# A change to a kernel

A Trainium2 kernel in raw Bass for eight cores. Each change is traced through the code before it is run; then its result is given, and at the end why.

## The inputs

The reference program's inputs, by name, type and shape, before any split over the cores:

~~~text
L0_attn_x: float32 [16, 512, 128]
L0_attn_ig_w: float32 [8, 16, 16]
L0_attn_ig_b: float32 [8, 16]
L0_attn_ag_w: float32 [8, 16, 16]
L0_attn_ag_b: float32 [8, 16]
L0_attn_a_param: float32 [128]
L0_ffn_wqkv: float32 [2, 128, 1536]
L0_ffn_q_scale: float32 [2, 64]
L0_ffn_k_scale: float32 [2, 64]
L0_ffn_wo: float32 [2, 512, 128]
L0_ffn_ln_g: float32 [2, 128]
L0_ffn_ln_b: float32 [2, 128]
L0_ffn_w1: float32 [2, 128, 682]
L0_ffn_b1: float32 [2, 682]
L0_ffn_w2: float32 [2, 341, 128]
L0_ffn_b2: float32 [2, 128]
~~~

## The kernel

This version passes the check below. Parts that the changes do not touch are left out, as marked.

~~~python
from contextlib import ExitStack
from itertools import count
import numpy as np
import concourse.bass as bass
from concourse import mybir
F32 = mybir.dt.float32
BF16 = mybir.dt.bfloat16
F32R = mybir.dt.float32r
ALU = mybir.AluOpType
ACT = mybir.ActivationFunctionType
AX = mybir.AxisListType
P = 128
CORES = 8
ALL_SEQS, TOKENS, DIM = 16, 512, 128
SEQS = ALL_SEQS // CORES
TPS = TOKENS // P
HEADS, DH, WINDOW = 8, 64, 64
INNER = HEADS * DH
# ... lines 19 to 22 left out
NCH = len(CHUNKS)
HALF = DIM // 2
WIDE = SEQS * P
# ... lines 26 to 31 left out
UNIT, PAIR, BETWEEN, NORMS, ONCE = range(5)
PE_AT = {
    UNIT: dict(qk=(-0.274, -0.244), values=(-0.012, 0.656), turn_q=(0.857, 0.963), turn_k=(0.987, 0.97),
               scores=(1.513, 1.032), probs_0=(2.031, 1.77), probs_1=(2.297, 1.851), times_v0=(2.388, 2.002),
# ... lines 36 to 40 left out
ACT_AT = {
# ... lines 42 to 44 left out
    BETWEEN: dict(copy_x=4.813, gate_tanh=5.581, decays=6.055, multiplier=6.58, prefixes=6.733),
    NORMS: dict(copy_y0=8.8),
# ... lines 47 to 65 stand in the diff
    PAIR: dict(store=17.01),
    BETWEEN: dict(),
    NORMS: dict(),
# ... lines 69 to 74 stand in the diff
MASKED = 1e25
HIGHEST = 3.0e38
C_IDENT, C_MASK, C_ROPE = 0, P, 3 * P
# ... lines 78 to 91 left out
    first = np.concatenate([np.concatenate([own, np.full_like(prev, MASKED)], 1), odd_rows], 0)
    other = np.concatenate([np.concatenate([own, prev], 1), odd_rows], 0)
    c[:, C_MASK:C_MASK + P], c[:, C_MASK + P:C_MASK + 2 * P] = first, other
    half = np.arange(0, DH, 2, dtype=np.float32)
    inv = (np.float32(1.0) / np.float32(10000.0) ** (half / np.float32(DH))).astype(np.float32)
# ... lines 97 to 99 left out
    scale = base[None, :] ** ((pos - TOKENS // 2) / float(WINDOW // 2))[:, None]
# ... lines 101 to 110 left out
        self.n, self.par = n, n % 2
        self.m, self.seq = divmod(n, SEQS)
# ... lines 113 to 116 left out
        self.m, self.n, self.par = m, SEQS * m, m % 2
# ... lines 118 to 120 left out
        self.cols = slice(P * self.tile, P * (self.tile + 1))
        self.cols_up = slice(P * self.tile + 1, P * (self.tile + 1) + 1)
        self.last = self.layer == LAYERS - 1
        self.begun = (self.call + 1) * TPS + self.tile
        self.ended = self.call * TPS + self.tile
        self.next = m + 1 if self.tile < TPS - 1 else m
# ... lines 127 to 138 left out
        for stage, after in when[UNIT].items():
            steps.append((start(u.n) + (after[u.par] if isinstance(after, tuple) else after), u.n, stage, u))
    return [(stage, u) for _, _, stage, u in sorted(steps, key=lambda step: step[:3])]
def due(value):
    return max(value, 0)
def build(nc, x_in, wqkv_in, wo_in, w1_in, w2_in, gate_in, small_in, consts, out):
    with ExitStack() as ctx:
        def sb(name, shape, dt=F32):
            return ctx.enter_context(nc.sbuf_tensor(name, shape, dt))
        def sem(name):
            return ctx.enter_context(nc.semaphore(name))
# ... lines 150 to 163 left out
        ones_bf = sb("ones_bf", [P, P], BF16)
        scratch = sb("scratch", [P, 8])
# ... lines 166 to 168 left out
        xs = sb("xs", [P, SEQS, TPS, DIM])
        Y = sb("Y", [P, SEQS, TOKENS + 1])
        Ym = sb("Ym", [P, SEQS, TOKENS + 1])
        hT = sb("hT", [P, 2, SEQS, P], F32R)
        hT_lo = sb("hT_lo", [P, 2, SEQS, P], F32R)
        sq = sb("sq", [P, 2 * INNER])
        rot = sb("rot", [P, 2, 2 * INNER])
        rsin = sb("rsin", [P, 2, 2 * INNER])
# ... lines 177 to 184 stand in the diff
        KT = sb("KT", [P, 4, SEQS, TPS, P])
        Vb = sb("Vb", [P, SEQS, TPS, HEADS, DH + 1])
        Va = sb("Va", [P, SEQS, TPS, HEADS, DH + 1])
        S = sb("S", [P, 2, 2, 4, P])
        mn = sb("mn", [P, 2, 8])
        PT = sb("PT", [P, 2, 2, 4, P])
        rinv = sb("rinv", [P, 2, 8])
        O = sb("O", [P, 2, HEADS, DH])
        OT = sb("OT", [P, 2, 4, SEQS, P])
        st6 = sb("st6", [P, SEQS, 6])
# ... lines 195 to 198 left out
        nb = sb("nb", [P, SEQS, DIM])
        mT = sb("mT", [P, 2, WIDE])
        gl = sb("gl", [P, 2, NCH, WIDE])
        gT = sb("gT", [P, 2, NCH, WIDE])
        yst = sb("yst", [P, 2 * TPS, SEQS, 6])
        ymv = sb("ymv", [P, 2 * TPS, SEQS, 2])
        yrs = sb("yrs", [P, 2 * TPS, SEQS])
        yn = sb("yn", [P, SEQS, DIM])
        xst = sb("xst", [P, TPS, SEQS, 6])
        xmv = sb("xmv", [P, TPS, SEQS, 2])
        xrs = sb("xrs", [P, TPS, SEQS])
        xn = sb("xn", [P, SEQS, DIM])
        R_n = sb("R_n", [P, WIDE])
        R_gate = sb("R_gate", [P, 2, WIDE])
        R_m = sb("R_m", [P, WIDE])
# ... lines 214 to 219 left out
        R_h = sb("R_h", [P, SEQS, P])
        ident = cst[:, C_IDENT:C_IDENT + P]
        twins = [ctx.enter_context(nc.psum_tensor(f"banks{2 * n}{2 * n + 1}", [P, 2, 512], F32)) for n in range(4)]
        banks = [twins[n // 2][:, n % 2] for n in range(8)]
# ... lines 224 to 228 left out
        set_p, set_d, set_b1, set_z, set_y = sem("set_p"), sem("set_d"), sem("set_b1"), sem("set_z"), sem("set_y")
        set_hi, set_lo, set_lo_v, set_lo_next = sem("set_hi"), sem("set_lo"), sem("set_lo_v"), sem("set_lo_next")
        set_rope, set_rope_2, set_rope_next, set_gb = (
            sem("set_rope"), sem("set_rope_2"), sem("set_rope_next"), sem("set_gb"))
        set_w1, set_dec = sem("set_w1"), sem("set_dec")
        pe_qk, pe_v, pe_qT, pe_kT = sem("pe_qk"), sem("pe_v"), sem("pe_qT"), sem("pe_kT")
# ... lines 235 to 241 stand in the diff
        dv_xst, dv_xag = sem("dv_xst"), sem("dv_xag")
        dv_gx, dv_G, dv_L = sem("dv_gx"), sem("dv_G"), sem("dv_L")
        dv_w, dv_S, dv_h, dv_x2 = sem("dv_w"), sem("dv_S"), sem("dv_h"), sem("dv_x2")
        dv_yst, dv_yag = sem("dv_yst"), sem("dv_yag")
        ac_hi, ac_sq, ac_ln, ac_rt, ac_rn, ac_v = (
            sem("ac_hi"), sem("ac_sq"), sem("ac_ln"), sem("ac_rt"), sem("ac_rn"), sem("ac_v"))
        ac_qT, ac_kT, ac_P, ac_OT = sem("ac_qT"), sem("ac_kT"), sem("ac_P"), sem("ac_OT")
        ac_nb, ac_mT, ac_gl = sem("ac_nb"), sem("ac_mT"), sem("ac_gl")
        ac_xT, ac_gate, ac_a, ac_m = sem("ac_xT"), sem("ac_gate"), sem("ac_a"), sem("ac_m")
# ... lines 251 to 270 stand in the diff
            return pair_cols.rearrange("p (s n) -> p s n", s=SEQS)
        block = ctx.enter_context(nc.Block())
# ... lines 273 to 277 left out
        def _(sp):
            def load_tile(t):
                sp.dma_start(xs[:, :, t, :], x_t[:, :, t, :]).then_inc(load_x[t], 16)
            def load_part(n):
                cols = slice(INNER * n, INNER * (n + 1))
# ... lines 283 to 318 left out
            stages = dict(move_values=move_values, store=store)
# ... lines 320 to 325 left out
        def _(pe):
# ... lines 327 to 329 left out
            def times_wqkv(o, u, n):
                cols = slice(INNER * n, INNER * (n + 1))
                hi, lo = hT[:, u.m % 2, u.seq], hT_lo[:, u.m % 2, u.seq]
                pe.matmul(o, hi, wqkv_hi[:, u.layer, cols], start=True, stop=False)
                pe.matmul(o, lo, wqkv_hi[:, u.layer, cols], start=False, stop=False)
# ... lines 335 to 347 stand in the diff
                times_wqkv(banks[bank], u, 2).then_inc(pe_v, 1)
                read[bank] = (ac_v, u.n + 1)
            def turn(bank, chunks, done, reader):
                pe.wait_ge(*free(bank))
                for c, chunk in enumerate(chunks):
                    m = pe.transpose(banks[bank][:, P * c:P * (c + 1)], chunk, ident)
                m.then_inc(done, 1)
# ... lines 355 to 389 stand in the diff
                    pe.wait_ge(moved[u.seq][u.tile], moves_done(u.tile, passes))
                    if u.tile > 0:
                        pe.wait_ge(moved[u.seq][u.tile - 1], moves_done(u.tile - 1, passes))
# ... lines 393 to 398 left out
                m.then_inc(pe_O, 1)
                read[bank] = (dv_O, u.n + 1)
# ... lines 401 to 409 stand in the diff
                for c in range(4):
                    m = pe.matmul(banks[bank][:, 0:WIDE], wo[:, p.layer, c, :], OT[:, p.par, c],
                                  start=(c == 0), stop=(c == 3))
                m.then_inc(pe_wo, 1)
# ... lines 414 to 428 stand in the diff
                                      w1[:, p.layer, HID * n + first:HID * n + first + rows], mT[:, p.par, :],
                                      start=True, stop=True)
                    m.then_inc(pe_h, 1)
                    read[bank] = (dv_gg, NCH * p.m + c + 1)
# ... lines 433 to 439 stand in the diff
                        rows = rows_down(c)
                        pe.wait_ge(dv_gg, NCH * p.m + c + 1)
                        m = pe.matmul(banks[bank][:, 0:WIDE], w2[0:rows, p.layer, c, :], gT[0:rows, p.par, c, :],
                                      start=(c == 0), stop=(c == NCH - 1))
                else:
                    for s in range(SEQS):
                        o = banks[bank][:, P * s:P * (s + 1)]
                        for c in range(NCH):
                            rows = rows_down(c)
# ... lines 449 to 452 left out
                        pe.matmul(o[:, 0:HALF], Ym[:, s, p.cols], cst[:, 0:HALF], start=False, stop=False)
                        m = pe.matmul(o[:, HALF:P], Ym[HALF:P, s, p.cols_up], cst[HALF:P, HALF:P], start=False, stop=True)
# ... lines 455 to 461 stand in the diff
                for l in range(LAYERS):
                    for n in range(2):
                        for c, (first, rows) in enumerate(CHUNKS):
                            col = (l * 2 + n) * NCH + c
                            m = pe.matmul(banks[bank][0:rows, 2 * col:2 * col + 1],
                                          w1[:, l, HID * n + first:HID * n + first + rows],
                                          small[:, S_LNB + l:S_LNB + l + 1], start=True, stop=True)
# ... lines 469 to 478 stand in the diff
                    m = pe.matmul(banks[bank][:, WIDE * n:WIDE * (n + 1)], gate_w[:, n, :], R_n[:], start=True, stop=True)
                m.then_inc(pe_gate, 1)
# ... lines 481 to 491 stand in the diff
                          out_proj=out_proj, norm_T=norm_T, bias_of_w1=bias_of_w1, x_T=x_T, gates=gates, back=back,
                          y0_T=y0_T)
# ... lines 494 to 496 left out
        def _(act):
            def copy(out_, in_):
                return act.activation(out_, in_, ACT.Copy)
# ... lines 500 to 504 left out
            def hi(p):
                if p.layer == 0:
                    act.wait_ge(ac_y0, p.call * TPS + p.tile + 1)
                else:
                    act.wait_ge(dv_y, p.m - TPS + 1)
                act.wait_ge(pe_v, due(SEQS * (p.m - 1)))
# ... lines 511 to 579 stand in the diff
                act.wait_ge(dv_gx, p.ended)
# ... lines 581 to 587 stand in the diff
                act.wait_ge(ac_gate, p.ended + 1)
                act.wait_ge(set_dec, 1)
                act.wait_ge(po_nx, p.ended)
# ... lines 591 to 597 stand in the diff
                act.wait_ge(dv_L, p.ended + 1)
                act.wait_ge(dv_w, p.ended)
                tables(LOG_EXP)
                act.activation(R_rec[:], R_L[:].rearrange("p s n -> p (s n)"), ACT.Exp, scale=-1.0)
                act.wait_ge(dv_h, p.ended)
                act.activation(R_pc[:], R_L[:], ACT.Exp).then_inc(ac_pc, 1)
            def copy_y0(p):
                act.wait_ge(pe_y0, p.begun + 1)
                act.wait_ge(set_y, 1)
                if p.call >= 0:
# ... lines 608 to 614 stand in the diff
                act.wait_ge(load_w[n], 16)
                copy(wqkv_hi[:, 0, cols], w_in[:, cols]).then_inc(set_hi, 1)
            def round_next(p):
                act.wait_ge(load_wn, 16)
                copy(wqkv_hi[:, 1], w_in[:]).then_inc(set_hi, 1)
# ... lines 620 to 629 left out
            stages = dict(hi=hi, squares=squares, values=values, norms=norms, copy_q=copy_q, copy_k=copy_k,
# ... lines 631 to 638 left out
        def _(pool):
# ... lines 640 to 651 left out
            def lo(p):
                pool.wait_ge(ac_hi, p.m + 1)
                pool.tensor_tensor(hT_lo[:, p.par], Y[:, :, p.cols], hT[:, p.par], ALU.subtract).then_inc(po_lo, 1)
            def rotate(u, n):
                pool.wait_ge(dv_rope, 2 * u.n + 1 + n)
                heads = slice(HEADS * n, HEADS * (n + 1))
# ... lines 658 to 665 stand in the diff
                                   ALU.mult).then_inc(po_k, 1)
            def less(u, half):
                pool.wait_ge(dv_mn, 2 * u.n + 1 + half)
                s4 = S[:, u.par, half]
                least = mn[:, u.par, 4 * half:4 * half + 4].unsqueeze(2).broadcast_to([P, 4, P])
                pool.tensor_tensor(s4, s4, least, ALU.subtract).then_inc(po_S, 1)
            def inverse_std(p):
                pool.wait_ge(dv_ag, p.m + 1)
                pool.tensor_scalar(mv[:, :, 1], mv[:, :, 1], EPS, None, ALU.add).then_inc(po_ve, 1)
                pool.wait_ge(ac_nb, p.m)
                pool.tensor_scalar(nm[:], mv[:, :, 0], -1.0, None, ALU.mult)
                pool.wait_ge(po_ve, p.m + 1)
# ... lines 678 to 705 stand in the diff
                pool.tensor_tensor(R_gx[:], R_gx[:], R_m[:], ALU.mult).then_inc(po_nx, 1)
            def rope_1(p):
                pool.wait_ge(load_c, LOADS_C)
                pool.wait_ge(load_r, LOADS_R)
                v, scale = rope_and_scale(1, slice(0, TPS))
                pool.tensor_tensor(v, v, scale, ALU.mult).then_inc(set_rope_next, 1)
            def rope_rest(p):
                pool.wait_ge(load_c, LOADS_C)
                pool.wait_ge(load_r, LOADS_R)
                v, scale = rope_and_scale(0, slice(1, TPS))
                pool.tensor_tensor(v, v, scale, ALU.mult).then_inc(set_rope_2, 1)
            def rest_part(n):
                cols = slice(INNER * n, INNER * (n + 1))
# ... lines 719 to 727 stand in the diff
        @block.vector
        def _(dve):
# ... lines 730 to 734 left out
            dve.memset(Y[:, :, 0:1], 0.0).then_inc(set_y, 1)
            def rope_of(u, n):
                dve.wait_ge((pe_qT, pe_kT)[n], due(u.n - 1))
# ... lines 738 to 768 stand in the diff
                mask = cst[:, C_MASK + (0 if u.tile == 0 else P):][:, 0:P]
# ... lines 770 to 799 stand in the diff
                dve.wait_ge(pe_mid, p.m + 1)
# ... lines 801 to 807 stand in the diff
                dve.wait_ge(po_nb, p.m)
                settle(dve)
# ... lines 810 to 812 left out
            def gated(p):
                for c, (_, rows) in enumerate(CHUNKS):
# ... lines 815 to 826 stand in the diff
                                                 op1=ALU.add)
                else:
                    dve.wait_ge(po_lo, p.next + 1)
# ... lines 830 to 832 left out
            def rest_wv(p):
                cols = slice(2 * INNER, 3 * INNER)
# ... lines 835 to 837 left out
            def rope_0(p):
                dve.wait_ge(load_c, LOADS_C)
                dve.wait_ge(load_r0, 16)
                v, scale = rope_and_scale(0, slice(0, 1))
                dve.tensor_tensor(v, v, scale, ALU.mult).then_inc(set_rope, 1)
            def rest_next(p):
                dve.wait_ge(set_hi, 4)
                dve.tensor_tensor(wqkv_lo[:, 1], w_in[:], wqkv_hi[:, 1], ALU.subtract).then_inc(set_lo_next, 1)
# ... lines 846 to 852 stand in the diff
                for l in range(LAYERS):
                    m = dve.tensor_scalar(w1[:, l], w1[:, l], small[:, S_LNG + l:S_LNG + l + 1], None, ALU.mult)
# ... lines 855 to 885 left out
            def x_stats(p):
                dve.wait_ge(dv_y, p.m + 1)
                stats(xst[:, p.ended], p, dv_xst)
            def x_aggr(p):
                dve.wait_ge(dv_xst, p.ended + 1)
                aggregate(xmv[:, p.ended], xst[:, p.ended], dv_xag)
            def scan(to, of, add, first, done):
                for s in range(SEQS):
# ... lines 894 to 899 stand in the diff
                scan(R_G[:, :, p.cols_up], R_gate[:, 1, :], one_col, lambda s: R_G[:, s, before:before + 1], dv_G)
            def floor(p):
                dve.wait_ge(dv_G, p.ended + 1)
                dve.wait_ge(set_dec, 1)
                dve.wait_ge(ac_pc, p.ended)
                dve.tensor_scalar(R_L[:], R_G[:, :, p.cols], decay[:, 0:1], float(np.log(1e-7)), ALU.mult, ALU.max)\
                    .then_inc(dv_L, 1)
            def gated_x(p):
# ... lines 908 to 911 left out
            def weigh_2(p):
# ... lines 913 to 915 left out
            def sums(p):
                dve.wait_ge(dv_w, p.ended + 1)
                dve.wait_ge(dv_h, due(p.ended - 1))
                scan(R_S[:, p.par], R_gx, zero_col, lambda s: R_S[:, 1 - p.par, s, P - 1:P] if p.tile else 0.0, dv_S)
            def state(p):
                dve.wait_ge(dv_S, p.ended + 1)
                dve.wait_ge(pe_back, p.ended)
                dve.tensor_tensor(R_h[:], R_pc[:], R_S[:, p.par], ALU.mult).then_inc(dv_h, 1)
# ... lines 924 to 930 stand in the diff
                stats(yst[:, p.begun], p, dv_yst)
            def y_aggr(p):
                dve.wait_ge(dv_yst, p.begun + 1)
# ... lines 934 to 943 stand in the diff
def kernel(L0_attn_x, L0_attn_ig_w, L0_attn_ig_b, L0_attn_ag_w, L0_attn_ag_b, L0_attn_a_param, L0_ffn_wqkv,
# ... lines 945 to 969 left out
    qk = np.stack([np.asarray(L0_ffn_q_scale, f), np.asarray(L0_ffn_k_scale, f)], axis=1)
# ... lines 971 to 984 left out
~~~

## The check

Each version is built for the chip and then run in the instruction-level simulator with its race detector on. The run must end, and the outputs must be finite and agree with the reference within bounds. A version can fail by a data race, a semaphore race, a deadlock, NaN or inf, wrong values, a read of memory that it has not written, or a refusal by the build. The simulator fills memory that was never written with NaN and refuses most reads of bytes that still belong to an earlier tile.

## Change 1, to the kernel above

~~~diff
--- before.py
+++ after.py
@@ -47,19 +47,19 @@
     ONCE: dict(round_wq=-133.572, round_wk=-41.347, round_wv=-16.994, round_next=1.21, half_bias=-28.971,
                exp_of_a=-47.999)}
 POOL_AT = {
-    UNIT: dict(rotate_q=(-0.504, -0.382), rotate_k=(0.039, -0.215), norm_k=(0.388, -0.113), less_0=(0.924, 0.783),
+    UNIT: dict(rotate_q=(-0.504, -0.382), rotate_k=(0.039, -0.215), refine=(0.3, -0.13), norm_k=(0.388, -0.113), less_0=(0.924, 0.783),
                less_1=(1.121, 0.936)),
     PAIR: dict(lo=-2.117, inverse_std=3.402),
-    BETWEEN: dict(x_norm=4.779, one_less=6.721, weigh=7.054),
-    NORMS: dict(y_norm=8.398),
+    BETWEEN: dict(x_std=4.779, weigh=7.054),
+    NORMS: dict(y_std=8.398),
     ONCE: dict(rest_wq=-22.0, rest_wk=-1.777, rope_rest=0.878, rope_1=2.692)}
 DVE_AT = {
-    UNIT: dict(rope_q=(-0.206, -0.237), rope_k=(0.295, 0.242), square_sums=(-0.18, -0.231), refine=(0.335, 0.422),
+    UNIT: dict(rope_q=(-0.206, -0.237), rope_k=(0.295, 0.242), square_sums=(-0.18, -0.231),
                row_least_0=(1.56, 1.121), row_least_1=(1.595, 1.126), invert=(2.131, 1.982), spread=(2.339, 2.068)),
     PAIR: dict(residual=3.635, mid_stats=3.67, mid_aggr=3.762, gated=4.582, result=4.894),
-    BETWEEN: dict(x_stats=4.942, x_aggr=5.017, sums_of_gate=6.667, floor=6.768, gated_x=7.637, weigh_2=7.82,
+    BETWEEN: dict(x_stats=4.942, x_aggr=5.017, x_norm=5.3, one_less=6.721, sums_of_gate=6.667, floor=6.768, gated_x=7.637, weigh_2=7.82,
                   sums=7.931, state=8.028, x2=8.269),
-    NORMS: dict(y_stats=8.3, y_aggr=8.426),
+    NORMS: dict(y_stats=8.3, y_aggr=8.426, y_norm=8.8),
     ONCE: dict(least_a=-22.304, rest_wv=-0.561, rope_0=-27.763, norm_of_w1=2.664, softplus=-2.407, rest_next=5.661)}
 SP_AT = {
     UNIT: dict(move_values=(-20.67, -19.8)),
@@ -69,6 +69,9 @@
     ONCE: dict()}
 BANK = dict(qk=(0, 6), values=5, turn_q=3, turn_k=7, scores=(7, 1), probs_0=4, probs_1=5, times_v=(4, 5), turn_o=3,
             out_proj=2, mid=2, norm_T=2, hidden=(2, 3, 7), down=1, x_T=4, gates=0, back=3, y0_T=1, bias_of_w1=2)
+def bank_of(stage, u, j=0):
+    at = BANK[stage]
+    return at[j] if isinstance(at, tuple) else at
 LOG_EXP, GELU_TANH, SQRT = "natural_log_exp_and_others", "gelu_and_others", "sqrt_and_others"
 QK_SCALE = 8.0
 EPS = 1e-5
@@ -177,8 +180,9 @@
         ss = sb("ss", [P, 2, 2 * HEADS])
         lns = sb("lns", [P, 2 * HEADS])
         rn0 = sb("rn0", [P, 2, 2 * HEADS])
-        rn0_2 = sb("rn0_2", [P, 2, 2 * HEADS])
+        half_rn2 = sb("half_rn2", [P, 2, 2 * HEADS])
         rv = sb("rv", [P, 2 * HEADS])
+        rest = sb("rest", [P, 2 * HEADS])
         rn = sb("rn", [P, 4, 2 * HEADS])
         half_neg = sb("half_neg", [P, SEQS])
         QT = sb("QT", [P, 4, 3, P])
@@ -235,7 +239,8 @@
         pe_S, pe_PT, pe_O, pe_OT, pe_wo = sem("pe_S"), sem("pe_PT"), sem("pe_O"), sem("pe_OT"), sem("pe_wo")
         pe_mid, pe_nT, pe_h, pe_w2 = sem("pe_mid"), sem("pe_nT"), sem("pe_h"), sem("pe_w2")
         pe_xT, pe_gate, pe_back, pe_y0 = sem("pe_xT"), sem("pe_gate"), sem("pe_back"), sem("pe_y0")
-        dv_rope, dv_sq, dv_sum, dv_rv, dv_rn = sem("dv_rope"), sem("dv_sq"), sem("dv_sum"), sem("dv_rv"), sem("dv_rn")
+        dv_rope, dv_sq, dv_sum = sem("dv_rope"), sem("dv_sq"), sem("dv_sum")
+        po_rv, po_rl, po_rn = sem("po_rv"), sem("po_rl"), sem("po_rn")
         dv_mn, dv_ri, dv_O = sem("dv_mn"), sem("dv_ri"), sem("dv_O")
         dv_r1, dv_st, dv_ag = sem("dv_r1"), sem("dv_st"), sem("dv_ag")
         dv_gg, dv_y = sem("dv_gg"), sem("dv_y")
@@ -251,20 +256,17 @@
         ac_pc, ac_y0 = sem("ac_pc"), sem("ac_y0")
         po_add, po_k, po_S, po_lo = sem("po_add"), sem("po_k"), sem("po_S"), sem("po_lo")
         po_ve, po_rs, po_nb = sem("po_ve"), sem("po_rs"), sem("po_nb")
-        po_xve, po_xrs, po_xn, po_yve, po_yrs, po_yn = (
-            sem("po_xve"), sem("po_xrs"), sem("po_xn"), sem("po_yve"), sem("po_yrs"), sem("po_yn"))
-        po_m, po_nx = sem("po_m"), sem("po_nx")
+        po_xve, po_xrs, po_yve, po_yrs = sem("po_xve"), sem("po_xrs"), sem("po_yve"), sem("po_yrs")
+        po_nx = sem("po_nx")
+        dv_xn, dv_yn, dv_m = sem("dv_xn"), sem("dv_yn"), sem("dv_m")
         def rope_and_scale(l, tiles):
             v = rope[:, l, tiles].rearrange("p t a n d -> p (t a) (n d)")
             scale = small[:, S_QK + l * 2 * DH:S_QK + (l + 1) * 2 * DH].unsqueeze(1)
             return v, scale.broadcast_to([P, 2 * (tiles.stop - tiles.start), 2 * DH])
         scratch_turn = count()
         def settle(eng):
-            if eng is nc.tensor:
-                eng.matmul(banks[BANK["scores"][0]][:, 0:64], ones_bf[:], ones_bf[:, 0:64], start=True, stop=True)
-            else:
-                n = next(scratch_turn) % 8
-                eng.memset(scratch[:, n:n + 1], 0.0)
+            n = next(scratch_turn) % 8
+            eng.memset(scratch[:, n:n + 1], 0.0)
         def halves(p):
             return (slice(0, HALF), p.cols), (slice(HALF, P), p.cols_up)
         def by_seq(pair_cols):
@@ -335,13 +337,14 @@
                 return pe.matmul(o, hi, wqkv_lo[:, u.layer, cols], start=False, stop=True)
             def qk(u):
                 pe.wait_ge(po_lo, u.m + 1)
-                for n, bank in enumerate(BANK["qk"]):
+                for n in range(2):
+                    bank = bank_of("qk", u, n)
                     pe.wait_ge(set_lo_next if u.layer else set_lo, 1 if u.layer else n + 1)
                     pe.wait_ge(*free(bank))
                     times_wqkv(banks[bank], u, n).then_inc(pe_qk, 1)
                     read[bank] = (dv_rope, 2 * u.n + 1 + n)
             def values(u):
-                bank = BANK["values"]
+                bank = bank_of("values", u)
                 pe.wait_ge(po_lo, u.m + 1)
                 pe.wait_ge(set_lo_next if u.layer else set_lo_v, 1)
                 pe.wait_ge(*free(bank))
@@ -355,35 +358,36 @@
                 read[bank] = reader
             def turn_q(u):
                 pe.wait_ge(po_add, 2 * u.n + 1)
-                turn(BANK["turn_q"], [rot[:, u.par, P * c:P * (c + 1)] for c in range(4)], pe_qT, (ac_qT, u.n + 1))
+                turn(bank_of("turn_q", u), [rot[:, u.par, P * c:P * (c + 1)] for c in range(4)], pe_qT, (ac_qT, u.n + 1))
             def turn_k(u):
                 pe.wait_ge(po_k, u.n + 1)
-                turn(BANK["turn_k"], [rot[:, u.par, P * c:P * (c + 1)] for c in range(4, 8)], pe_kT, (ac_kT, u.n + 1))
+                turn(bank_of("turn_k", u), [rot[:, u.par, P * c:P * (c + 1)] for c in range(4, 8)], pe_kT, (ac_kT, u.n + 1))
             def scores(u):
                 pe.wait_ge(ac_qT, u.n + 1)
                 pe.wait_ge(ac_kT, u.n + 1)
-                for bank in BANK["scores"]:
+                two = [bank_of("scores", u, e) for e in range(2)]
+                for bank in two:
                     pe.wait_ge(*free(bank))
-                settle(pe)
+                pe.matmul(banks[two[0]][:, 0:64], ones_bf[:], ones_bf[:, 0:64], start=True, stop=True)
                 r = u.tile
                 for j in range(4):
                     for e in range(2):
                         rows = slice(64 * e, 64 * e + 64)
                         kh = KT[rows, j, u.seq].rearrange("p t (w n) -> p (t w) n", n=WINDOW)
                         ka = kh[:, 0:8:7, :] if r == 0 else kh[:, 2 * r:(2 * r - 2 if r > 1 else 0):-1, :]
-                        o = banks[BANK["scores"][e]][:, P * j:P * (j + 1)]
+                        o = banks[two[e]][:, P * j:P * (j + 1)]
                         q = QT[rows, j, u.n % 3]
                         pe.matmul(o[0:64], q[:, 0:64], ka, start=True, stop=True)
                         m = pe.matmul(o[64:128], q[:, 64:128], KT[rows, j, u.seq, r, :], start=True, stop=True)
                 m.then_inc(pe_S, 1)
-                for bank in BANK["scores"]:
+                for bank in two:
                     read[bank] = (dv_mn, 2 * u.n + 2)
             def probs_T(u, half):
                 pe.wait_ge(po_S, 2 * u.n + 1 + half)
-                turn(BANK[f"probs_{half}"], [S[:, u.par, half, j, :] for j in range(4)], pe_PT,
+                turn(bank_of(f"probs_{half}", u), [S[:, u.par, half, j, :] for j in range(4)], pe_PT,
                      (ac_P, 2 * u.n + 1 + half))
             def times_v(u, half):
-                bank = BANK["times_v"][half]
+                bank = bank_of("times_v", u, half)
                 pe.wait_ge(ac_P, 2 * u.n + 1 + half)
                 if half == 0:
                     passes = u.n // PASS + 1
@@ -401,9 +405,9 @@
             def turn_o(u):
                 pe.wait_ge(dv_O, u.n + 1)
                 o = O[:, u.par].rearrange("p h d -> p (h d)")
-                turn(BANK["turn_o"], [o[:, P * c:P * (c + 1)] for c in range(4)], pe_OT, (ac_OT, u.n + 1))
+                turn(bank_of("turn_o", u), [o[:, P * c:P * (c + 1)] for c in range(4)], pe_OT, (ac_OT, u.n + 1))
             def out_proj(p):
-                bank = BANK["out_proj"]
+                bank = bank_of("out_proj", p)
                 pe.wait_ge(ac_OT, SEQS * (p.m + 1))
                 pe.wait_ge(load_2, LOADS_2)
                 pe.wait_ge(*free(bank))
@@ -414,15 +418,15 @@
                 read[bank] = (dv_r1, p.m + 1)
             def mid(p):
                 pe.wait_ge(dv_r1, p.m + 1)
-                turn(BANK["mid"], [Ym[:, s, p.cols] for s in range(SEQS)], pe_mid, (ac_nb, p.m + 1))
+                turn(bank_of("mid", p), [Ym[:, s, p.cols] for s in range(SEQS)], pe_mid, (ac_nb, p.m + 1))
             def norm_T(p):
                 pe.wait_ge(ac_nb, p.m + 1)
-                turn(BANK["norm_T"], [nb[:, s, :] for s in range(SEQS)], pe_nT, (ac_mT, p.m + 1))
+                turn(bank_of("norm_T", p), [nb[:, s, :] for s in range(SEQS)], pe_nT, (ac_mT, p.m + 1))
             def hidden(p):
                 pe.wait_ge(ac_mT, p.m + 1)
                 pe.wait_ge(set_w1, 1)
                 for c, (first, rows) in enumerate(CHUNKS):
-                    bank = BANK["hidden"][c]
+                    bank = bank_of("hidden", p, c)
                     pe.wait_ge(*free(bank))
                     for n in (1, 0):
                         m = pe.matmul(banks[bank][0:rows, WIDE * n:WIDE * (n + 1)],
@@ -433,7 +437,7 @@
             def rows_down(c):
                 return CHUNKS[c][1] + (c == NCH - 1)
             def down(p):
-                bank = BANK["down"]
+                bank = bank_of("down", p)
                 pe.wait_ge(*free(bank))
                 if not p.last:
                     for c in range(NCH):
@@ -455,7 +459,7 @@
                 m.then_inc(pe_w2, 1)
                 read[bank] = (dv_y, p.m + 1)
             def bias_of_w1(p):
-                bank = BANK["bias_of_w1"]
+                bank = bank_of("bias_of_w1", p)
                 pe.wait_ge(load_2, LOADS_2)
                 pe.wait_ge(load_c, LOADS_C)
                 pe.wait_ge(*free(bank))
@@ -469,10 +473,10 @@
                 m.then_inc(set_b1, 1)
                 read[bank] = (set_w1, 1)
             def x_T(p):
-                pe.wait_ge(po_xn, p.ended + 1)
-                turn(BANK["x_T"], [xn[:, s, :] for s in range(SEQS)], pe_xT, (ac_xT, p.ended + 1))
+                pe.wait_ge(dv_xn, p.ended + 1)
+                turn(bank_of("x_T", p), [xn[:, s, :] for s in range(SEQS)], pe_xT, (ac_xT, p.ended + 1))
             def gates(p):
-                bank = BANK["gates"]
+                bank = bank_of("gates", p)
                 pe.wait_ge(ac_xT, p.ended + 1)
                 pe.wait_ge(*free(bank))
                 for n in (1, 0):
@@ -481,11 +485,11 @@
                 read[bank] = (ac_gate, p.ended + 1)
             def back(p):
                 pe.wait_ge(dv_h, p.ended + 1)
-                turn(BANK["back"], [R_h[:, s, :] for s in range(SEQS)], pe_back, (dv_x2, p.ended + 1))
+                turn(bank_of("back", p), [R_h[:, s, :] for s in range(SEQS)], pe_back, (dv_x2, p.ended + 1))
             def y0_T(p):
                 pe.wait_ge(load_c, LOADS_C)
-                pe.wait_ge(po_yn, p.begun + 1)
-                turn(BANK["y0_T"], [yn[:, s, :] for s in range(SEQS)], pe_y0, (ac_y0, p.begun + 1))
+                pe.wait_ge(dv_yn, p.begun + 1)
+                turn(bank_of("y0_T", p), [yn[:, s, :] for s in range(SEQS)], pe_y0, (ac_y0, p.begun + 1))
             stages = dict(qk=qk, values=values, turn_q=turn_q, scores=scores, turn_k=turn_k, mid=mid,
                           probs_0=lambda u: probs_T(u, 0), probs_1=lambda u: probs_T(u, 1), down=down, hidden=hidden,
                           times_v0=lambda u: times_v(u, 0), times_v1=lambda u: times_v(u, 1), turn_o=turn_o,
@@ -511,69 +515,69 @@
                 copy(hT[:, p.par], Y[:, :, p.cols]).then_inc(ac_hi, 1)
             def squares(u):
                 act.wait_ge(dv_sq, u.n)
-                for n, bank in enumerate(BANK["qk"]):
+                for n in range(2):
                     act.wait_ge(pe_qk, 2 * u.n + 1 + n)
-                    act.activation(sq[:, INNER * n:INNER * (n + 1)], banks[bank], ACT.Square).then_inc(ac_sq, 1)
+                    act.activation(sq[:, INNER * n:INNER * (n + 1)], banks[bank_of("qk", u, n)], ACT.Square).then_inc(ac_sq, 1)
             def norms(u):
                 act.wait_ge(dv_sum, u.n + 1)
                 tables(LOG_EXP)
                 act.activation(lns[:], ss[:, u.par], ACT.Ln, scale=float(2.0 ** 16)).then_inc(ac_ln, 1)
                 act.wait_ge(ac_ln, u.n + 1)
-                act.wait_ge(dv_rn, due(u.n - 1))
+                act.wait_ge(po_rn, due(u.n - 1))
                 act.activation(rn0[:, u.par], lns[:], ACT.Exp, scale=-0.5, bias=root_bias[:]).then_inc(ac_rt, 1)
                 act.wait_ge(ac_rt, u.n + 1)
-                act.activation(rn0_2[:, u.par], rn0[:, u.par], ACT.Square).then_inc(ac_rn, 1)
+                act.activation(half_rn2[:, u.par], rn0[:, u.par], ACT.Square, scale=float(np.sqrt(0.5))).then_inc(ac_rn, 1)
             def values(u):
                 act.wait_ge(pe_v, u.n + 1)
                 act.wait_ge(pe_O, due(2 * (u.n - PASS + 1)))
                 if u.n >= PASS:
                     act.wait_ge(moved[u.seq][u.tile], moves_done(u.tile, u.n // PASS))
-                v = banks[BANK["values"]].rearrange("p (h d) -> p h d", h=HEADS)
+                v = banks[bank_of("values", u)].rearrange("p (h d) -> p h d", h=HEADS)
                 copy(Vb[:, u.seq, u.tile, :, 0:DH], v).then_inc(ac_v, 1)
             def copy_q(u):
                 act.wait_ge(pe_qT, u.n + 1)
                 act.wait_ge(pe_S, due(u.n - 2))
-                copy(QT[:, :, u.n % 3, :], banks[BANK["turn_q"]].rearrange("p (c n) -> p c n", c=4)).then_inc(ac_qT, 1)
+                copy(QT[:, :, u.n % 3, :], banks[bank_of("turn_q", u)].rearrange("p (c n) -> p c n", c=4)).then_inc(ac_qT, 1)
             def copy_k(u):
                 act.wait_ge(pe_kT, u.n + 1)
                 act.wait_ge(pe_S, due(u.n - PASS + SEQS + 1))
-                copy(KT[:, :, u.seq, u.tile, :], banks[BANK["turn_k"]].rearrange("p (c n) -> p c n", c=4))\
+                copy(KT[:, :, u.seq, u.tile, :], banks[bank_of("turn_k", u)].rearrange("p (c n) -> p c n", c=4))\
                     .then_inc(ac_kT, 1)
             def exps(u, half):
                 act.wait_ge(pe_PT, 2 * u.n + 1 + half)
                 act.wait_ge(pe_O, due(2 * (u.n - 2) + 1 + half))
                 tables(LOG_EXP)
-                act.activation(PT[:, u.par, half].rearrange("p j n -> p (j n)"), banks[BANK[f"probs_{half}"]], ACT.Exp,
+                act.activation(PT[:, u.par, half].rearrange("p j n -> p (j n)"), banks[bank_of(f"probs_{half}", u)], ACT.Exp,
                                scale=-1.0).then_inc(ac_P, 1)
             def copy_out(u):
                 act.wait_ge(pe_OT, u.n + 1)
                 act.wait_ge(pe_wo, due(u.m - 1))
-                copy(OT[:, u.m % 2, :, u.seq, :], banks[BANK["turn_o"]].rearrange("p (c n) -> p c n", c=4))\
+                copy(OT[:, u.m % 2, :, u.seq, :], banks[bank_of("turn_o", u)].rearrange("p (c n) -> p c n", c=4))\
                     .then_inc(ac_OT, 1)
             def mid_norm(p):
                 act.wait_ge(po_nb, p.m + 1)
                 act.wait_ge(pe_nT, p.m)
                 for s in range(SEQS):
-                    m = act.activation(nb[:, s, :], banks[BANK["mid"]][:, P * s:P * (s + 1)], ACT.Identity,
+                    m = act.activation(nb[:, s, :], banks[bank_of("mid", p)][:, P * s:P * (s + 1)], ACT.Identity,
                                        scale=rs[:, s:s + 1], bias=nmr[:, s:s + 1])
                 m.then_inc(ac_nb, 1)
             def copy_norm(p):
                 act.wait_ge(pe_nT, p.m + 1)
                 act.wait_ge(pe_h, due(NCH * (p.m - 1)))
-                copy(mT[:, p.par, :], banks[BANK["norm_T"]][:, 0:WIDE]).then_inc(ac_mT, 1)
+                copy(mT[:, p.par, :], banks[bank_of("norm_T", p)][:, 0:WIDE]).then_inc(ac_mT, 1)
             def gelu(p):
                 act.wait_ge(set_w1, 1)
                 tables(GELU_TANH)
                 for c, (_, rows) in enumerate(CHUNKS):
                     act.wait_ge(pe_h, NCH * p.m + c + 1)
                     act.wait_ge(dv_gg, due(NCH * (p.m - 2) + c + 1))
-                    act.activation(gl[0:rows, p.par, c, :], banks[BANK["hidden"][c]][0:rows, WIDE:2 * WIDE], ACT.Gelu,
+                    act.activation(gl[0:rows, p.par, c, :], banks[bank_of("hidden", p, c)][0:rows, WIDE:2 * WIDE], ACT.Gelu,
                                    bias=b1c[0:rows, p.layer, 1, c:c + 1]).then_inc(ac_gl, 1)
             def copy_x(p):
                 act.wait_ge(pe_xT, p.ended + 1)
                 act.wait_ge(pe_gate, p.ended)
                 act.wait_ge(dv_gx, p.ended)
-                copy(R_n[:], banks[BANK["x_T"]][:, 0:WIDE]).then_inc(ac_xT, 1)
+                copy(R_n[:], banks[bank_of("x_T", p)][:, 0:WIDE]).then_inc(ac_xT, 1)
             def gate_tanh(p):
                 act.wait_ge(pe_gate, p.ended + 1)
                 act.wait_ge(set_gb, 1)
@@ -581,7 +585,7 @@
                 act.wait_ge(dv_G, p.ended)
                 tables(GELU_TANH)
                 for n in (1, 0):
-                    m = act.activation(R_gate[:, n, :], banks[BANK["gates"]][:, WIDE * n:WIDE * (n + 1)], ACT.Tanh,
+                    m = act.activation(R_gate[:, n, :], banks[bank_of("gates", p)][:, WIDE * n:WIDE * (n + 1)], ACT.Tanh,
                                        scale=0.5, bias=gate_bh[:, n:n + 1])
                 m.then_inc(ac_gate, 1)
             def decays(p):
@@ -591,7 +595,7 @@
                 tables(LOG_EXP)
                 act.activation(R_m[:], R_gate[:, 1, :], ACT.Exp, scale=decay[:, 1:2], bias=decay[:, 1:2]).then_inc(ac_a, 1)
             def multiplier(p):
-                act.wait_ge(po_m, p.ended + 1)
+                act.wait_ge(dv_m, p.ended + 1)
                 tables(SQRT)
                 act.activation(R_m[:], R_m[:], ACT.Sqrt, scale=-0.25).then_inc(ac_m, 1)
             def prefixes(p):
@@ -608,7 +612,7 @@
                     act.wait_ge(po_lo, p.next + 1)
                     act.wait_ge(dv_r1, p.next - TPS + 1)
                 for rows, cols in halves(p):
-                    m = copy(Y[rows, :, cols], by_seq(banks[BANK["y0_T"]][rows, 0:WIDE]))
+                    m = copy(Y[rows, :, cols], by_seq(banks[bank_of("y0_T", p)][rows, 0:WIDE]))
                 m.then_inc(ac_y0, 1)
             def round_part(n):
                 cols = slice(INNER * n, INNER * (n + 1))
@@ -658,8 +662,16 @@
                 c4 = rot[:, u.par].rearrange("p (h f d) -> p h f d", f=2, d=DH // 2)
                 s4 = rsin[:, u.par].rearrange("p (h f d) -> p h f d", f=2, d=DH // 2)
                 pool.tensor_tensor(c4[:, heads], c4[:, heads], s4[:, heads, 1::-1, :], ALU.add).then_inc(po_add, 1)
+            def refine(u):
+                pool.wait_ge(ac_rn, u.n + 1)
+                pool.tensor_tensor(rv[:], half_rn2[:, u.par], ss[:, u.par], ALU.mult).then_inc(po_rv, 1)
+                pool.wait_ge(po_rv, u.n + 1)
+                pool.tensor_scalar(rest[:], rv[:], -1.0, 1.5, ALU.mult, ALU.add).then_inc(po_rl, 1)
+                pool.wait_ge(po_rl, u.n + 1)
+                pool.wait_ge(dv_mn, due(2 * (u.n - 3)))
+                pool.tensor_tensor(rn[:, u.n % 4], rest[:], rn0[:, u.par], ALU.mult).then_inc(po_rn, 1)
             def norm_k(u):
-                pool.wait_ge(dv_rn, u.n + 1)
+                pool.wait_ge(po_rn, u.n + 1)
                 pool.wait_ge(po_add, 2 * u.n + 2)
                 c3 = rot[:, u.par, INNER:2 * INNER].rearrange("p (h d) -> p h d", d=DH)
                 pool.tensor_tensor(c3, c3, rn[:, u.n % 4, HEADS:2 * HEADS].unsqueeze(2).broadcast_to([P, HEADS, DH]),
@@ -678,28 +690,16 @@
                 pool.tensor_tensor(rs[:], mv[:, :, 1], half_neg[:], ALU.pow).then_inc(po_rs, 1)
                 pool.wait_ge(po_rs, p.m + 1)
                 pool.tensor_tensor(nmr[:], nm[:], rs[:], ALU.mult).then_inc(po_nb, 1)
-            def normalise(to, p, k, mean_var, roots, ve, rs_done, done):
+            def inverse_stds(k, mean_var, roots, ve, rs_done):
                 pool.tensor_scalar(mean_var[:, :, 1], mean_var[:, :, 1], EPS, None, ALU.add).then_inc(ve, 1)
                 pool.wait_ge(ve, k + 1)
                 pool.tensor_tensor(roots, mean_var[:, :, 1], half_neg[:], ALU.pow).then_inc(rs_done, 1)
-                pool.wait_ge(rs_done, k + 1)
-                for s in range(SEQS):
-                    m = pool.tensor_scalar(to[:, s, :], xs[:, s, p.tile, :], mean_var[:, s, 0:1], roots[:, s:s + 1],
-                                           ALU.subtract, ALU.mult)
-                m.then_inc(done, 1)
-            def x_norm(p):
-                k = p.ended
-                pool.wait_ge(dv_xag, k + 1)
-                pool.wait_ge(pe_xT, k)
-                normalise(xn, p, k, xmv[:, k], xrs[:, k], po_xve, po_xrs, po_xn)
-            def y_norm(p):
-                k = p.begun
-                pool.wait_ge(dv_yag, k + 1)
-                pool.wait_ge(pe_y0, k)
-                normalise(yn, p, k, ymv[:, k], yrs[:, k], po_yve, po_yrs, po_yn)
-            def one_less(p):
-                pool.wait_ge(ac_a, p.ended + 1)
-                pool.tensor_scalar(R_m[:], R_m[:], 1.0, -1e-7, ALU.subtract, ALU.min).then_inc(po_m, 1)
+            def x_std(p):
+                pool.wait_ge(dv_xag, p.ended + 1)
+                inverse_stds(p.ended, xmv[:, p.ended], xrs[:, p.ended], po_xve, po_xrs)
+            def y_std(p):
+                pool.wait_ge(dv_yag, p.begun + 1)
+                inverse_stds(p.begun, ymv[:, p.begun], yrs[:, p.begun], po_yve, po_yrs)
             def weigh(p):
                 pool.wait_ge(ac_m, p.ended + 1)
                 pool.wait_ge(dv_gx, p.ended + 1)
@@ -719,9 +719,9 @@
                 pool.wait_ge(set_hi, n + 1)
                 pool.tensor_tensor(wqkv_lo[:, 0, cols], w_in[:, cols], wqkv_hi[:, 0, cols], ALU.subtract)\
                     .then_inc(set_lo, 1)
-            stages = dict(lo=lo, rotate_q=lambda u: rotate(u, 0), rotate_k=lambda u: rotate(u, 1), norm_k=norm_k,
+            stages = dict(lo=lo, refine=refine, rotate_q=lambda u: rotate(u, 0), rotate_k=lambda u: rotate(u, 1), norm_k=norm_k,
                           less_0=lambda u: less(u, 0), less_1=lambda u: less(u, 1), rope_1=rope_1, rope_rest=rope_rest,
-                          inverse_std=inverse_std, x_norm=x_norm, y_norm=y_norm, one_less=one_less, weigh=weigh,
+                          inverse_std=inverse_std, x_std=x_std, y_std=y_std, weigh=weigh,
                           rest_wq=lambda p: rest_part(0), rest_wk=lambda p: rest_part(1))
             for stage, u in in_order(POOL_AT):
                 stages[stage](u)
@@ -738,31 +738,22 @@
                 if n == 0:
                     dve.wait_ge(set_rope_next if u.layer else set_rope_2 if u.tile else set_rope, 1)
                 dve.wait_ge(ac_sq, 2 * u.n + 1 + n)
-                q3 = banks[BANK["qk"][n]].rearrange("p (h d) -> p h d", d=DH)
+                q3 = banks[bank_of("qk", u, n)].rearrange("p (h d) -> p h d", d=DH)
                 for cs, buf in enumerate((rot, rsin)):
                     table = rope[:, u.layer, u.tile, cs, n, :].unsqueeze(1).broadcast_to([P, HEADS, DH])
                     m = dve.tensor_tensor(buf[:, u.par, 512 * n:512 * (n + 1)].rearrange("p (h d) -> p h d", d=DH),
                                           q3, table, ALU.mult)
                 m.then_inc(dv_rope, 1)
             def square_sums(u):
-                dve.wait_ge(dv_rn, due(u.n - 1))
+                dve.wait_ge(po_rn, due(u.n - 1))
                 dve.wait_ge(ac_sq, 2 * u.n + 2)
                 dve.tensor_reduce(ss[:, u.par], sq[:].rearrange("p (h d) -> p h d", d=DH), AX.X, ALU.add)\
                     .then_inc(dv_sq, 1)
                 dve.wait_ge(dv_sq, u.n + 1)
                 dve.tensor_scalar(ss[:, u.par], ss[:, u.par], 1e-24, None, ALU.max).then_inc(dv_sum, 1)
-            def refine(u):
-                dve.wait_ge(ac_rn, u.n + 1)
-                dve.scalar_tensor_tensor(out=rv[:], in0=rn0_2[:, u.par], scalar=-0.5, in1=ss[:, u.par], op0=ALU.mult,
-                                         op1=ALU.mult).then_inc(dv_rv, 1)
-                dve.wait_ge(dv_rv, u.n + 1)
-                dve.wait_ge(dv_mn, due(2 * (u.n - 3)))
-                dve.wait_ge(po_k, due(u.n - 3))
-                dve.scalar_tensor_tensor(out=rn[:, u.n % 4], in0=rv[:], scalar=1.5, in1=rn0[:, u.par], op0=ALU.add,
-                                         op1=ALU.mult).then_inc(dv_rn, 1)
             def row_least(u, half):
                 dve.wait_ge(pe_S, u.n + 1)
-                dve.wait_ge(dv_rn, u.n + 1)
+                dve.wait_ge(po_rn, u.n + 1)
                 dve.wait_ge(pe_PT, due(2 * (u.n - 1)))
                 dve.wait_ge(load_m, 16)
                 settle(dve)
@@ -770,30 +761,30 @@
                 for h in range(4 * half, 4 * half + 4):
                     j, e = divmod(h, 2)
                     m = dve.tensor_tensor_reduce(
-                        S[:, u.par, half, h % 4, :], banks[BANK["scores"][e]][:, P * j:P * (j + 1)], mask,
+                        S[:, u.par, half, h % 4, :], banks[bank_of("scores", u, e)][:, P * j:P * (j + 1)], mask,
                         rn[:, u.n % 4, h:h + 1], HIGHEST, ALU.add, ALU.min, mn[:, u.par, h:h + 1])
                 m.then_inc(dv_mn, 1)
-            def weighted():
-                first, second = BANK["times_v"]
+            def weighted(u):
+                first, second = bank_of("times_v", u, 0), bank_of("times_v", u, 1)
                 assert first % 2 == 0 and second == first + 1
                 return twins[first // 2][:, :, 0:4 * (DH + 1)].rearrange("p b (h d) -> p b h d", h=4)
             def invert(u):
                 dve.wait_ge(pe_O, 2 * u.n + 2)
                 dve.wait_ge(dv_O, u.n - 1 if u.n else 0)
-                dve.reciprocal(rinv[:, u.par].rearrange("p (b h) -> p b h", b=2), weighted()[:, :, :, DH])\
+                dve.reciprocal(rinv[:, u.par].rearrange("p (b h) -> p b h", b=2), weighted(u)[:, :, :, DH])\
                     .then_inc(dv_ri, 1)
             def spread(u):
                 dve.wait_ge(dv_ri, u.n + 1)
                 dve.wait_ge(pe_OT, due(u.n - 1))
                 inv = rinv[:, u.par].rearrange("p (b h) -> p b h", b=2).unsqueeze(3).broadcast_to([P, 2, 4, DH])
-                dve.tensor_tensor(O[:, u.par].rearrange("p (b h) d -> p b h d", b=2), weighted()[:, :, :, 0:DH], inv,
+                dve.tensor_tensor(O[:, u.par].rearrange("p (b h) d -> p b h d", b=2), weighted(u)[:, :, :, 0:DH], inv,
                                   ALU.mult).then_inc(dv_O, 1)
             def residual(p):
                 dve.wait_ge(pe_wo, p.m + 1)
                 dve.wait_ge(pe_mid, due(p.next - TPS + 1))
                 dve.wait_ge(dv_y, due(p.next - TPS + 1))
                 for rows, cols in halves(p):
-                    m = dve.tensor_tensor(Ym[rows, :, cols], by_seq(banks[BANK["out_proj"]][rows, 0:WIDE]),
+                    m = dve.tensor_tensor(Ym[rows, :, cols], by_seq(banks[bank_of("out_proj", p)][rows, 0:WIDE]),
                                           Y[rows, :, cols], ALU.add)
                 m.then_inc(dv_r1, 1)
             def mid_stats(p):
@@ -801,7 +792,7 @@
                 dve.wait_ge(dv_ag, p.m)
                 settle(dve)
                 for s in range(SEQS):
-                    m = dve.bn_stats(st6[:, s, :], banks[BANK["mid"]][:, P * s:P * (s + 1)])
+                    m = dve.bn_stats(st6[:, s, :], banks[bank_of("mid", p)][:, P * s:P * (s + 1)])
                 m.then_inc(dv_st, 1)
             def mid_aggr(p):
                 dve.wait_ge(dv_st, p.m + 1)
@@ -815,12 +806,12 @@
                     dve.wait_ge(ac_gl, NCH * p.m + c + 1)
                     dve.wait_ge(pe_w2, due(p.m - 1))
                     dve.scalar_tensor_tensor(
-                        out=gT[0:rows, p.par, c, :], in0=banks[BANK["hidden"][c]][0:rows, 0:WIDE],
+                        out=gT[0:rows, p.par, c, :], in0=banks[bank_of("hidden", p, c)][0:rows, 0:WIDE],
                         scalar=b1c[0:rows, p.layer, 0, c:c + 1], in1=gl[0:rows, p.par, c, :], op0=ALU.add, op1=ALU.mult)\
                         .then_inc(dv_gg, 1)
             def result(p):
                 dve.wait_ge(pe_w2, p.m + 1)
-                o = banks[BANK["down"]]
+                o = banks[bank_of("down", p)]
                 if p.last:
                     x = xs[:, :, p.tile, :]
                     m = dve.scalar_tensor_tensor(out=x, in0=by_seq(o[:, 0:WIDE]), scalar=0.5, in1=x, op0=ALU.mult,
@@ -846,7 +837,7 @@
             def norm_of_w1(p):
                 dve.wait_ge(set_b1, 1)
                 n = LAYERS * 2 * NCH
-                sums = banks[BANK["bias_of_w1"]][:, 0:2 * n].rearrange("p (n a) -> p n a", a=2)
+                sums = banks[bank_of("bias_of_w1", p)][:, 0:2 * n].rearrange("p (n a) -> p n a", a=2)
                 for c, (_, rows) in enumerate(CHUNKS):
                     dve.tensor_tensor(b1c[0:rows].rearrange("p l n c -> p (l n) c")[:, :, c],
                                       sums[0:rows, c:n:NCH, 0], small[0:rows, S_B1 + c:S_B1 + n:NCH], ALU.add)
@@ -894,6 +885,22 @@
                     m = dve.tensor_tensor_scan(to[:, s, :], of[:, P * s:P * (s + 1)], add[:].broadcast_to([P, P]),
                                                first(s), ALU.add, ALU.add)
                 m.then_inc(done, 1)
+            def normalise(to, p, mean_var, roots, done):
+                for s in range(SEQS):
+                    m = dve.tensor_scalar(to[:, s, :], xs[:, s, p.tile, :], mean_var[:, s, 0:1], roots[:, s:s + 1],
+                                          ALU.subtract, ALU.mult)
+                m.then_inc(done, 1)
+            def x_norm(p):
+                dve.wait_ge(po_xrs, p.ended + 1)
+                dve.wait_ge(pe_xT, p.ended)
+                normalise(xn, p, xmv[:, p.ended], xrs[:, p.ended], dv_xn)
+            def y_norm(p):
+                dve.wait_ge(po_yrs, p.begun + 1)
+                dve.wait_ge(pe_y0, p.begun)
+                normalise(yn, p, ymv[:, p.begun], yrs[:, p.begun], dv_yn)
+            def one_less(p):
+                dve.wait_ge(ac_a, p.ended + 1)
+                dve.tensor_scalar(R_m[:], R_m[:], 1.0, -1e-7, ALU.subtract, ALU.min).then_inc(dv_m, 1)
             def sums_of_gate(p):
                 before = p.cols.start
                 dve.wait_ge(ac_gate, p.ended + 1)
@@ -924,7 +931,7 @@
             def x2(p):
                 dve.wait_ge(pe_back, p.ended + 1)
                 x = xs[:, :, p.tile, :]
-                dve.tensor_tensor(x, by_seq(banks[BANK["back"]][:, 0:WIDE]), x, ALU.add).then_inc(dv_x2, 1)
+                dve.tensor_tensor(x, by_seq(banks[bank_of("back", p)][:, 0:WIDE]), x, ALU.add).then_inc(dv_x2, 1)
             def y_stats(p):
                 dve.wait_ge(load_x[p.tile], 16)
                 dve.wait_ge(dv_x2, due(p.ended + 1))
@@ -934,10 +941,10 @@
                 aggregate(ymv[:, p.begun], yst[:, p.begun], dv_yag)
             stages = dict(rope_q=lambda u: rope_of(u, 0), rope_k=lambda u: rope_of(u, 1), square_sums=square_sums,
                           row_least_0=lambda u: row_least(u, 0), row_least_1=lambda u: row_least(u, 1), invert=invert,
-                          spread=spread, mid_stats=mid_stats, refine=refine, result=result, gated=gated,
+                          spread=spread, mid_stats=mid_stats, result=result, gated=gated,
                           residual=residual, mid_aggr=mid_aggr, rest_wv=rest_wv, rope_0=rope_0, rest_next=rest_next,
                           norm_of_w1=norm_of_w1, least_a=least_a, softplus=softplus, x_stats=x_stats, x_aggr=x_aggr,
-                          gated_x=gated_x, sums_of_gate=sums_of_gate, floor=floor, weigh_2=weigh_2, sums=sums,
+                          x_norm=x_norm, y_norm=y_norm, one_less=one_less, gated_x=gated_x, sums_of_gate=sums_of_gate, floor=floor, weigh_2=weigh_2, sums=sums,
                           state=state, x2=x2, y_stats=y_stats, y_aggr=y_aggr)
             for stage, u in in_order(DVE_AT):
                 stages[stage](u)
~~~

### Trace

1. The diff, in order.
- The order tables: `refine` goes from `DVE_AT` to `POOL_AT` at (0.3, -0.13). `x_norm`, `y_norm` and `one_less` go to `DVE_AT` at 5.3, 8.8 and 6.721. Pool keeps `x_std` and `y_std`.
- `bank_of` replaces direct `BANK` lookups on PE, ACT and DVE.
- Buffers: `rn0_2` becomes `half_rn2`, and `rest` [P, 16] fp32 is new.
- Semaphores: `dv_rv`, `dv_rn`, `po_xn`, `po_yn` and `po_m` go; `po_rv`, `po_rl`, `po_rn`, `dv_xn`, `dv_yn` and `dv_m` come.
- `settle` loses its PE branch, and `scores` issues that matmul itself.
- `norms` writes a scaled square. `square_sums`, `row_least` and `norm_k` wait on `po_rn`.
- `normalise` is rebuilt on DVE, and `inverse_stds` on Pool.

2. Banks. `bank_of("qk", u, 1)` gives 6, `bank_of("scores", u, 0)` gives 7, and `bank_of("values", u)` gives the integer 5. `bank_of("hidden", p, c)` gives 2, 3, 7. `probs_0` gives 4 and `times_v` gives 4 and 5, so the assert in `weighted(u)` holds (4 even, 5 = 4 + 1). Every printed value equals the old one. The settling matmul still writes `banks[7][:, 0:64]` after both `free` waits. Bank use is unchanged.

3. Space and semaphore count. `rest` adds 64 bytes per partition, and `half_rn2` has the size of `rn0_2`. There are six new semaphores against five removed, one more in all. Whether that passes a limit cannot be totalled from the printed lines; the growth is one.

4. Arithmetic of `refine`. ACT computes `half_rn2 = (rn0 * sqrt(0.5))^2 = 0.5 rn0^2`. Pool computes `rv = half_rn2 * ss`, `rest = rv * -1 + 1.5`, then `rn = rest * rn0`. The old form was `(rn0^2 * -0.5 * ss + 1.5) * rn0`. These agree up to fp32 rounding. All operands are SBUF fp32, so the Trainium skill's PSUM page, which bars GpSimd from PSUM, is respected.

5. Are the three Pool operations ordered among themselves? `rv` is read after `po_rv >= u.n+1`, and `rest` after `po_rl >= u.n+1`. For u=0 the values are 1 and 1, for u=5 they are 6 and 6, with one increment per unit each. `refine(u+1)` overwrites `rv` after `refine(u)` waited for `po_rl`, so its reader is complete. `rest` is overwritten only after `refine(u+1)` waited for `po_rv`, raised by a Pool operation issued behind the reader of `rest`, so that reader is complete. The Trainium skill's GPSIMD page says core k owns partitions 16k to 16k+15 and that the hazard is a read of another core's partitions, which this is not.

6. `rn` has four slots. `refine(4)` writes slot 0, last read by unit 0 in `row_least` and `norm_k`. `due(2*(4-3))` is 2, and both `row_least` halves of unit 0 give `dv_mn` = 2. The wait `po_k >= u.n-3` is gone; its reader `norm_k(0)` is now earlier on the same Pool queue, and `refine(4)` waits for `po_rv` and `po_rl`, raised by Pool operations issued after it, before it writes the slot. For unit 9 the slot is 1 and the wait is 12, the second half of unit 5. This closes.

7. Double buffers `ss`, `rn0`, `half_rn2`. `square_sums(u)` waits `po_rn >= u-1`: at u=2 this is 1, so `refine(0)` has finished reading slot 0. `norms(u)` has the same wait before writing `rn0` and `half_rn2`. `po_rn` is attached to the last operation of `refine`, and `rv`'s own read of `ss` is known complete through `po_rv`. `row_least` waits `po_rn >= u.n+1` before its pointer read, which now crosses engines properly, and `norm_k` does too.

8. Does Pool order close a cycle? Within a unit, Pool runs `rotate_k`, `refine`, `norm_k`: 0.039, 0.3, 0.388 for even and -0.215, -0.13, -0.113 for odd. `refine(u)` needs `norms(u)`, which needs `square_sums(u)`, which needs only `refine(u-2)`. DVE `square_sums(u)` sits before `rope_k(u)`. `less_0(u)` follows `refine(u)`, and `row_least(u)` needs it, so the direction is forward. `norm_k(u)` already waited for the same result before. No new cycle appears among the printed unit stages.

9. `x_norm` on DVE. `x_std` waits `dv_xag >= k+1` and raises `po_xve` and `po_xrs`; DVE waits `po_xrs >= k+1`, then `pe_xT >= k` before overwriting `xn`. For k=0 these are 1 and 0, for k=3 they are 4 and 3. `xmv` mean came from DVE's own completed `x_aggr`, through `dv_xag` and `po_xrs`. `xs` was complete before `x_stats` through `dv_y`. PE waits `dv_xn >= k+1`, raised once on the last sequence. `y_norm` matches with `begun`, `pe_y0` and `dv_yn`; `x2` is covered by the `dv_x2` wait in `y_stats`.

10. `one_less` on DVE. It waits `ac_a >= k+1`, writes `R_m` in place and raises `dv_m`; `multiplier` waits for it and `weigh` follows `ac_m`. DVE order is `sums_of_gate` 6.667, `one_less` 6.721, `floor` 6.768. `floor` feeds `prefixes`, which is after `multiplier` on ACT. `decays` needs `ac_gate` and `po_nx >= k`. No cycle.

11. Can the DVE positions 5.3 and 8.8 stop the queues? `x_aggr` is at 5.017, and DVE work of a later unit placed between 5.017 and 5.3 would wait on PE and ACT. If ACT's `copy_x` (4.813) precedes that unit's `exps`, the chain `copy_x`, `x_T`, `x_norm`, `invert`, `times_v`, `exps` would close. The body of `start`, the exps' ACT positions and the PE position of `x_T` are left out. The same question holds for `y_norm` against `y0_T`. Nothing printed establishes the cycle, so it stays a risk and not a finding.

12. DVE work inserted next to neighbours. `normalise` reads pointer scalars `mean_var` and `roots` behind completed semaphores, and both start at partition 0, as does `xs`; the held and hang conditions are not met. `tensor_scalar` is legal on DVE. Printed uses of removed names are all replaced.

13. Forecast. No race, stale slot or wrong count was found. The riskiest new access is `refine` overwriting `rn[:, u.n % 4]`, closed by `dv_mn >= 2*(u.n-3)` and, for `norm_k`, by the `po_rv` and `po_rl` waits. The remaining doubt is a cyclic wait from the new places of `x_norm` and `y_norm`, which the printed lines cannot show. A pass is the more likely outcome.

Verdict before the run: it passes the check (chance of passing: 70 in 100).

### Result

The version passed the check.

## Why change 1 passed

A near version produced NaN or inf:

~~~text
NonfiniteError: rinv has 512 nonfinite elements, 0.78125%
~~~

From that version to this one:

~~~diff
--- before.py
+++ after.py
@@ -183,5 +183,5 @@
         half_rn2 = sb("half_rn2", [P, 2, 2 * HEADS])
         rv = sb("rv", [P, 2 * HEADS])
-        rv_less = sb("rv_less", [P, 2 * HEADS])
+        rest = sb("rest", [P, 2 * HEADS])
         rn = sb("rn", [P, 4, 2 * HEADS])
         half_neg = sb("half_neg", [P, SEQS])
@@ -667,8 +667,8 @@
                 pool.tensor_tensor(rv[:], half_rn2[:, u.par], ss[:, u.par], ALU.mult).then_inc(po_rv, 1)
                 pool.wait_ge(po_rv, u.n + 1)
-                pool.tensor_scalar(rv_less[:], rv[:], -1.5, None, ALU.add).then_inc(po_rl, 1)
+                pool.tensor_scalar(rest[:], rv[:], -1.0, 1.5, ALU.mult, ALU.add).then_inc(po_rl, 1)
                 pool.wait_ge(po_rl, u.n + 1)
                 pool.wait_ge(dv_mn, due(2 * (u.n - 3)))
-                pool.tensor_tensor(rn[:, u.n % 4], rv_less[:], rn0[:, u.par], ALU.mult).then_inc(po_rn, 1)
+                pool.tensor_tensor(rn[:, u.n % 4], rest[:], rn0[:, u.par], ALU.mult).then_inc(po_rn, 1)
             def norm_k(u):
                 pool.wait_ge(po_rn, u.n + 1)
~~~

The place most easily broken is the sign of `rn` after `refine` moved to Pool. The removed DVE form gave `(1.5 - 0.5*rn0^2*ss) * rn0`. The new one keeps that sign with `pool.tensor_scalar(rest[:], rv[:], -1.0, 1.5, ALU.mult, ALU.add)`, because `rv` is now positive.

The near version wrote `rv - 1.5`, so every `rn` was negative. `norm_k` multiplies K by one `rn` and `row_least` passes the other as the scalar, so the two minus signs cancel in the score itself. They do not cancel in the mask if that scalar multiplies score plus mask. The failing run supports this reading, since a scale applied before the mask would leave S unchanged.

Masked entries of +1e25 then become hugely negative. `ALU.min` picks them as the least, and the exponential with `scale=-1.0` sends the allowed keys to 0. A denominator that sums only such keys is 0, and `dve.reciprocal` into `rinv` gives inf, which is the buffer the message names. Which rows reach 0 depends on left-out lines of `times_v` and of the mask, so that link is likely, not shown. The deciding rule comes from the code read together with the failing run: `rn` must stay positive because it also scales the mask. The ordering of `refine` stands on the `ac_rn`, `po_rv`, `po_rl`, `po_rn` and `dv_mn` waits.

On a chip. No chip run of this version is shown, and a pass in the simulator leaves that open.

The trace in hindsight. The forecast was right. Step 4 decided it: it recomputed `rest` and `rn` and found the old formula, sign included, though it never asked what a negative `rn` does to the mask.

Step 8 is false in "which needs only `refine(u-2)`": `square_sums` also has `dve.wait_ge(ac_sq, 2 * u.n + 2)`, which leads through `squares` and `pe_qk` to Pool's `lo`, and `refine` itself waits for `dv_mn`.

Step 11 rested on left-out lines (`start`, the ACT and PE tables); the pass settles that the new places of `x_norm` and `y_norm` close no cycle. It also settles the one extra semaphore left open in step 3.

To carry over. When a formula is split over other instructions, recompute the sign of each intermediate. Follow a scale into every term it multiplies, the mask included, even where two flipped signs cancel in the main product.
